# A change to a kernel

A Trainium2 kernel in raw Bass. Each change is traced through the code before it is run; then its result is given, and at the end why.

## The inputs

From the reference program:

~~~python
kernel_name = 'mk_perceiver_d1_seqx_r8_1e815f'
~~~

The reference program's inputs, by name, type and shape:

~~~text
x: float32 [64, 32, 128]
ctx_1024: float32 [64, 257, 128]
mask_Bx1xSxS2_ik1: int32 [64, 1, 32, 257]
L0_xattn_w_out: float32 [128, 128]
L0_xattn_b_out: float32 [128]
L0_attn_Wq: float32 [128, 128]
L0_attn_bq: float32 [128]
L0_attn_Wk: float32 [128, 128]
L0_attn_bk: float32 [128]
L0_attn_Wv: float32 [128, 128]
L0_attn_bv: float32 [128]
L0_attn_Wo: float32 [128, 128]
L0_attn_norm_w: float32 [8]
L0_ffn_Wr: float32 [128, 8]
L0_ffn_W1: float32 [8, 128, 512]
L0_ffn_b1: float32 [8, 512]
L0_ffn_W2: float32 [8, 512, 128]
L0_ffn_b2: float32 [8, 128]
~~~

## The kernel

This version passes the check below. Parts that the changes do not touch are left out, as marked.

~~~python
import concourse.bass as bass
from concourse import mybir
from contextlib import ExitStack
import numpy as np
B, S, D = 64, 32, 128
SK = 257
H, DH = 16, 8
# ... lines 8 to 14 stand in the diff
ETF = 6
LN_EPS = 1e-5
RMS_EPS = float(np.finfo(np.float32).eps)
XSCALE = float(np.float32(1.0) / np.sqrt(np.float32(D)))
BIG = 1.0035028776097996e22
CONST_PARTS = [("ident", P), ("head16", H), ("head4", 4), ("hsame", 32), ("causal", S), ("cos", DH), ("sin", DH),
               ("before", P), ("ones", P), ("pick", GB * P), ("diag16", 16), ("tileno", ET), ("rev", E), ("fill", NT)]
# ... lines 22 to 57 left out
def perceiver_block(nc, x, ctx, mask, w_out_t, b_out, wqkv_t, bqkv, wo_t, norm_w, wr, w1, b1, w2, b2, consts, out, xs_dram, ys_dram):
# ... lines 59 to 61 left out
    AX = mybir.AxisListType
    ds = bass.ds
    stack = ExitStack()
    with stack:
        def sb(name, shape, dt=fp32):
            return stack.enter_context(nc.sbuf_tensor(name, shape, dt))
        def sem(name):
            return stack.enter_context(nc.semaphore(name))
        def after(eng, s, value):
            if isinstance(value, int) and value <= 0:
                return
            eng.wait_ge(s, value)
        C = sb("C", [P, CONST_N])
        def const(name, rows=P):
            lo, hi = CONST_AT[name]
            return C[0:rows, lo:hi]
        ident = const("ident")
        X = sb("X", [P, NT, D])
        XB = sb("XB", [P, NT, D])
        bout_bc = sb("bout_bc", [P, D])
        wout_sb = sb("wout_sb", [P, D])
# ... lines 83 to 89 stand in the diff
        pick_bf = sb("pick_bf", [P, GB, P], bf16)
        area = [sb(f"area{k}", [P, 4096]) for k in range(2)]
        KN, PN = GB * SK, 4 * (SK + 1)
        attn_area = sb("attn_area", [P, 2 * KN + 2 * PN])
        V = [area[1][:, 2048 + 1024 * u:3072 + 1024 * u].rearrange("p (k b d) -> p k b d", k=2, b=GB) for u in range(2)]
# ... lines 95 to 99 left out
        QB = [area[0][:, 2048 * u:2048 * (u + 1)].rearrange("p (b h q) -> p b h q", b=GB, h=H) for u in range(2)]
# ... lines 101 to 106 left out
        PLS = sb("PLS", [16, P])
        VLX = sb("VLX", [16, GB, P])
        PT = [[area[1][:, 1024 * k + 512 * v:1024 * k + 512 * v + 512] for v in range(2)] for k in range(2)]
        OSB = sb("OSB", [P, 512])
# ... lines 111 to 122 stand in the diff
        QS = [attn_area[:, GB * H * S * u:GB * H * S * (u + 1)].rearrange("p (b n) -> p b n", b=GB) for u in range(2)]
        PS = [sb(f"PS{u}", [P, H * S]) for u in range(2)]
        PM = [sb(f"PM{u}", [P, H * S]) for u in range(2)]
        OM2 = [sb(f"OM2{u}", [P, 4, P]) for u in range(2)]
# ... lines 127 to 148 left out
        R = stack.enter_context(nc.psum_tensor("R", [P, 4, 512], fp32))
        T, O, M = ([stack.enter_context(nc.psum_tensor(f"T{k}", [P, 512], fp32)) for k in range(2)],
                   stack.enter_context(nc.psum_tensor("O", [P, 512], fp32)),
                   stack.enter_context(nc.psum_tensor("M", [P, 512], fp32)))
        c_in = sem("c_in"); x_in = sem("x_in"); kl_in = sem("kl_in"); vl_in = sem("vl_in"); w_in = sem("w_in"); wb_in = sem("wb_in")
        moe_in = sem("moe_in")
        v_in = [[sem(f"v_in{h}{u}") for u in range(2)] for h in range(2)]
        mk_in = [sem(f"mk_in{u}") for u in range(2)]
        ln_st = sem("ln_st"); ln_a = sem("ln_a"); ln_b = sem("ln_b"); ln_c = sem("ln_c"); ln_var = sem("ln_var"); ln_eps = sem("ln_eps"); ln_pow = sem("ln_pow"); ln_rs = sem("ln_rs")
        mh_set = sem("mh_set"); xb_ready = sem("xb_ready"); pk_ready = sem("pk_ready")
        ktl_tr = sem("ktl_tr"); ktl_all = sem("ktl_all")
        rows_done = sem("rows_done"); max_done = sem("max_done"); exp_done = sem("exp_done")
        tr0 = sem("tr0"); tr1 = sem("tr1"); ev0 = sem("ev0"); ev1 = sem("ev1"); pv_done = sem("pv_done")
        mb_ready = sem("mb_ready"); xh_ready = sem("xh_ready"); ktl_ready = sem("ktl_ready")
        kt_tr = sem("kt_tr"); kt_ready = sem("kt_ready"); qt_tr = sem("qt_tr"); qt_ready = sem("qt_ready"); qb_ready = sem("qb_ready")
        plc = sem("plc"); plt = sem("plt"); pl_ready = sem("pl_ready"); vlx_ready = sem("vlx_ready"); left_done = sem("left_done")
        rz_done = sem("rz_done"); a_ready = sem("a_ready"); zm_done = sem("zm_done"); osb_ready = sem("osb_ready"); om_ready = sem("om_ready")
# ... lines 166 to 172 stand in the diff
        y2_done = sem("y2_done"); x2_done = sem("x2_done")
        xm_ready = sem("xm_ready"); xm_tr = sem("xm_tr"); xmt_ready = sem("xmt_ready"); lg_done = sem("lg_done"); lg_tiles = sem("lg_tiles")
        dve_step = sem("dve_step"); le_in = sem("le_in"); le_ready = sem("le_ready"); oh_ready = sem("oh_ready"); cnt_done = sem("cnt_done"); slot_ready = sem("slot_ready"); te_ready = sem("te_ready")
        scattered = sem("scattered"); xc_ready = sem("xc_ready"); xs_in0 = sem("xs_in0"); xs_in1 = sem("xs_in1")
        xs_tr = sem("xs_tr"); xst_ready = sem("xst_ready"); up_done = sem("up_done"); hb_ready = sem("hb_ready"); hg_ready = sem("hg_ready")
        ht_tr = sem("ht_tr"); ht_ready = sem("ht_ready"); down_done = sem("down_done"); ys_ready = sem("ys_ready"); ys_out = sem("ys_out")
        yg_in = [sem(f"yg_in{t}") for t in range(NT)]; res_ready = sem("res_ready"); out_sent = sem("out_sent")
        block = stack.enter_context(nc.Block())
        def tiles(eng, body, count=NT):
            body(0, 0)
            body(1, 1)
            with eng.Fori(1, count // 2) as i:
                body(2 * i, 0)
                body(2 * i + 1, 1)
            if count % 2:
                body(count - 1, 0)
        def attention_stages(eng, body):
# ... lines 190 to 198 left out
            body(NT, 0, cur=False)
            body(NT + 1, 1, cur=False, mid=False)
            body(NT + 2, 0, cur=False, mid=False)
        def expert_stages(eng, body):
            def stage(j, u):
                if isinstance(j, int):
                    body(j, u, j < ET, 1 <= j <= ET, 2 <= j <= ET + 1, j >= 3)
                else:
                    body(j, u, True, True, True, True)
            for j in range(ETF):
                stage(j, j % 2)
            with eng.Fori(ETF // 2, ET // 2) as i:
                stage(2 * i, 0)
                stage(2 * i + 1, 1)
# ... lines 213 to 225 stand in the diff
        def _(sp):
            sp.dma_start(C[:, :], consts).then_inc(c_in, 16)
            sp.dma_start(X[:, :, :], x.rearrange("(t b) q d -> (b q) t d", b=GB)).then_inc(x_in, 16)
            sp.dma_start(kl_rows[:, :], ctx[:, SK - 1, :]).then_inc(kl_in, 16)
            def rows_of(v, n):
                return v.rearrange("(a n) -> a n", a=1).broadcast_to([P, n])
            def group(G, u, cur, nxt, prev):
                if nxt:
                    w = 1 - u
                    after(sp, mb_ready, G)
                    sp.dma_start(MK[w][:, :], mask[ds(4 * (G + 1), GB), 0, :, :].rearrange("b q k -> (b q) k")).then_inc(mk_in[w], 16)
                    for half in range(2):
                        after(sp, pv_done, 4 * G - 2 + 2 * half)
                        src = ctx[ds(4 * (G + 1) + 2 * half, 2), :, :]
# ... lines 240 to 242 left out
                if isinstance(G, int) and G == -1:
                    sp.dma_start(bout_bc[:, :], b_out.rearrange("(a n) -> a n", a=1).broadcast_to([P, D])).then_inc(wb_in, 16)
                    sp.dma_start(wout_sb[:, :], w_out_t).then_inc(w_in, 16)
                    sp.dma_start(wqkv_sb[:, :], wqkv_t).then_inc(bw_in, 16)
                    sp.dma_start(wo_sb[:, :], wo_t).then_inc(bw_in, 16)
                    sp.dma_start(bqkv_bc[:, :], rows_of(bqkv, 3 * D)).then_inc(bw_in, 16)
                    sp.dma_start(nw_bc[:, :], rows_of(norm_w, DH)).then_inc(bw_in, 16)
                    sp.dma_start(wr_sb[:, :], wr).then_inc(bw_in, 16)
# ... lines 251 to 253 left out
                    sp.dma_start(xs_dram.rearrange("(j p) d -> p j d", p=P), zrow[:, :].rearrange("p (a d) -> p a d", a=1).broadcast_to([P, ET, D])).then_inc(xs_zero, 16)
                    for b in range(GB):
                        sp.dma_start(VLR[4 * b:4 * b + 4, :, :],
                                     ctx.rearrange("(t b) k d -> b k t d", b=GB)[b:b + 1, SK - 1, :, :].broadcast_to([4, NT, D])).then_inc(vl_in, 16)
# ... lines 258 to 272 left out
        @block.vector
        def _(dve):
            def ln_stats(r):
# ... lines 276 to 292 stand in the diff
            dve.wait_ge(c_in, 16)
            nc.vector.tensor_copy(pick_bf[:, :, :], const("pick").rearrange("p (b n) -> p b n", b=GB)).then_inc(pk_ready, 1)
            dve.wait_ge(ktl_tr, 1)
            nc.vector.tensor_copy(KTL[:, :], T[0][:, 0:B]).then_inc(ktl_all, 1)
            dve.wait_ge(ktl_all, 1)
            nc.vector.tensor_tensor(XB[:, :, :], X[:, :, :], bout_bc[:, :].rearrange("p (a d) -> p a d", a=1).broadcast_to([P, NT, D]), ALU.add).then_inc(xb_ready, 1)
# ... lines 299 to 304 stand in the diff
                        for pair in range(2):
# ... lines 306 to 316 stand in the diff
                        nc.vector.tensor_copy(PT[1][(s + 1) % 2][:, :], T[1][:, :]).then_inc(ev1, 1)
                    if s == 0 and nxt:
                        after(dve, rows_done, 16 * G)
                        dve.wait_ge(mk_in[w], 8 * (G + 3 - w))
                        nc.vector.tensor_scalar(MB[w][:, :], MK[w][:, :], 0.0, -BIG, ALU.is_equal, ALU.mult).then_inc(mb_ready, 1)
                        nc.vector.tensor_copy(KT[w][:, :, SK - 1], KTL[:, ds(4 * (G + 1), GB)]).then_inc(ktl_ready, 1)
# ... lines 323 to 328 stand in the diff
                        dve.wait_ge(plt, G)
# ... lines 330 to 335 stand in the diff
                    if s == 1 and nxt:
                        dve.wait_ge(qt_tr, G + 2)
                        after(dve, qb_ready, 4 * (G + 1))
                        nc.vector.tensor_copy(QT[:, :], M[:, P:2 * P]).then_inc(qt_ready, 1)
                    if s == 2 and prev:
                        dve.wait_ge(zm_done, G)
                        dve.wait_ge(osb_ready, G)
# ... lines 343 to 393 stand in the diff
                    dve.wait_ge(z_done, t - 2)
                    after(dve, y2_done, t - 4)
                    nc.vector.tensor_tensor(OM2[v][:, :, :].rearrange("p h (b q) -> p b h q", b=GB), R[:, :, 0:P].rearrange("p b (h q) -> p b h q", h=4),
                                            const("head4").rearrange("p (a h c) -> p a h c", a=1, c=1).broadcast_to([P, GB, 4, S]), ALU.mult).then_inc(om2_ready, 1)
                if cur:
                    dve.wait_ge(kq_ready, t + 1)
                    after(dve, s_done, t - 1)
                    for b in (2, 3):
                        nc.vector.tensor_tensor(QS[u][:, b, :].rearrange("p (h q) -> p h q", h=H),
                                                KQ[u][:, P + b * S:P + (b + 1) * S].rearrange("p (a q) -> p a q", a=1).broadcast_to([P, H, S]),
                                                const("head16").rearrange("p (h a) -> p h a", a=1).broadcast_to([P, H, S]), ALU.mult).then_inc(qsd_ready, 1)
                if mid:
                    dve.wait_ge(ps_ready, t)
                    after(dve, z_done, t - 2)
                    nc.vector.tensor_tensor(PM[v][:, :].rearrange("p (h q) -> p h q", q=S), PS[v][:, :].rearrange("p (h q) -> p h q", q=S),
                                            const("causal").rearrange("p (a q) -> p a q", a=1).broadcast_to([P, 16, S]), ALU.mult).then_inc(pm_ready, 1)
                if end:
                    dve.wait_ge(y2_done, t - 2)
                    nc.vector.tensor_tensor(X[:, one(t - 3), :], M[:, 0:D].rearrange("p (a d) -> p a d", a=1), XB[:, one(t - 3), :], ALU.add).then_inc(x2_done, 1)
                    dve.wait_ge(x2_done, t - 2)
                    nc.vector.bn_stats(stats[:, one(t - 3), :], X[:, one(t - 3), :]).then_inc(ln_st, 1)
# ... lines 415 to 424 stand in the diff
            def step(ins):
                count[0] += 1
                ins.then_inc(dve_step, 1)
                dve.wait_ge(dve_step, count[0])
            TT, TS, RED = nc.vector.tensor_tensor, nc.vector.tensor_scalar, nc.vector.tensor_reduce
            def per_e(v):
                return v[:, :].rearrange("p (t a) -> p t a", a=1).broadcast_to([P, NT, E])
            dve.wait_ge(lg_done, NT)
            step(nc.vector.tensor_copy(LG[:, :, :], O[:, 0:NT * E].rearrange("p (t e) -> p t e", e=E)))
            step(RED(r1[:, :], LG[:, :, :], AX.X, ALU.max))
            TT(LE[:, :, :], LG[:, :, :], per_e(r1), ALU.subtract).then_inc(le_in, 1)
            dve.wait_ge(le_ready, 1)
            step(RED(r2[:, :], LP[:, :, :], AX.X, ALU.add))
            step(nc.vector.reciprocal(r1[:, :], r2[:, :]))
# ... lines 439 to 445 left out
            nc.vector.tensor_copy(SL[:, :, :], M[:, 0:NT * E].rearrange("p (t e) -> p t e", e=E)).then_inc(dve_step, 1)
# ... lines 447 to 477 left out
            def expert(j, u, cur, up, turn, down):
                v = 1 - u
                if up:
# ... lines 481 to 483 left out
                    nc.vector.tensor_tensor(HB[v][:, :].rearrange("p (a f) -> p a f", a=1), R[:, v:v + 1, :], B1[:, one(e), :], ALU.add).then_inc(hb_ready, 1)
                if down:
                    e = dve.value_load(te[0:1, one(j - 3)], min_val=0, max_val=E - 1)
                    dve.wait_ge(down_done, j - 2)
                    nc.vector.tensor_tensor(YS[:, one(j - 3), :], (O, M)[v][:, 0:D].rearrange("p (a d) -> p a d", a=1), B2[:, one(e), :], ALU.add).then_inc(ys_ready, 1)
            expert_stages(dve, expert)
            for t in range(NT):
                dve.wait_ge(yg_in[t], 16)
                nc.vector.scalar_tensor_tensor(YG[:, t, :], YG[:, t, :], pmax[:, t:t + 1], X[:, t, :], ALU.mult, ALU.add).then_inc(res_ready, 1)
        @block.scalar
        def _(act):
            def group(G, u, cur, nxt, prev):
                w = 1 - u
                for s in range(GB):
                    n = 4 * G + s
                    if s == 2 and prev:
                        act.wait_ge(left_done, G)
                        nc.scalar.activation(OSB[:, :], O[:, :], ACT.Copy).then_inc(osb_ready, 1)
                    if cur:
                        after(act, tr1, n - 1)
                        after(act, plc, n - 1)
                        for g in range(4):
                            act.wait_ge(max_done, 2 * n + g // 2 + 1)
                            nc.scalar.activation(PR[s % 2][:, g, 0:SK], R[:, g, 0:SK], ACT.Exp, bias=NM[s % 2][:, g:g + 1],
                                                 accum_out=ZS[u][:, 4 * s + g:4 * s + g + 1]).then_inc(exp_done, 1)
                    if (cur if s else prev):
                        act.wait_ge(tr0, n)
                        after(act, pv_done, n - 2)
                        nc.scalar.activation(PT[0][(s + 1) % 2][:, :], T[0][:, :], ACT.Copy).then_inc(ev0, 1)
                    if s == 0 and cur:
                        act.wait_ge(kt_tr, 2 * G + 2)
                        nc.scalar.activation(KT[u][:, 2:4, 0:2 * P], M[:, :].rearrange("p (b k) -> p b k", b=2), ACT.Copy).then_inc(kt_ready, 1)
                    if s == 3 and nxt:
# ... lines 517 to 532 stand in the diff
                    act.wait_ge(qk_tr, t + 1)
                    after(act, s_done, t - 1)
                    nc.scalar.activation(KQ[u][:, :], O[:, 0:2 * P], ACT.Copy).then_inc(kq_ready, 1)
                if mid:
                    after(act, z_done, t - 2)
                    nc.scalar.activation(VS[v][:, :].rearrange("p (a d) -> p a d", a=1), QKV[:, one(t - 1), 2 * D:3 * D], ACT.Copy).then_inc(vs_ready, 1)
                    act.wait_ge(s_done, t)
                    after(act, pm_ready, t - 2)
                    nc.scalar.activation(PS[v][:, :], T[v][:, :], ACT.Square, scale=1.0 / DH).then_inc(ps_ready, 1)
            attention_stages(act, attend)
            def router_in(t, u):
                act.wait_ge(xm_tr, t + 1)
                after(act, lg_done, t - 1)
                nc.scalar.activation(XNT[u][:, :], T[u][:, 0:P], ACT.Copy).then_inc(xmt_ready, 1)
# ... lines 547 to 549 left out
            def expert(j, u, cur, up, turn, down):
                v = 1 - u
                if cur:
                    act.wait_ge(xs_tr, j + 1)
                    after(act, up_done, j - 1)
                    nc.scalar.activation(XST[u][:, :], T[u][:, 0:P], ACT.Copy).then_inc(xst_ready, 1)
# ... lines 556 to 559 left out
                if turn:
                    act.wait_ge(ht_tr, j - 1)
                    after(act, down_done, j - 3)
                    nc.scalar.activation(HT[u][:, :, :], R[:, 2 + u, :].rearrange("p (c n) -> p c n", c=FC), ACT.Copy).then_inc(ht_ready, 1)
            expert_stages(act, expert)
        @block.gpsimd
        def _(pool):
            nc.gpsimd.memset(zrow[:, :], 0.0).then_inc(zr_set, 1)
# ... lines 568 to 574 stand in the diff
            pool.wait_ge(vl_in, 64)
            def group(G, u, cur, nxt, prev):
                w = 1 - u
                for s in range(GB):
                    n = 4 * G + s
                    if cur:
                        pool.wait_ge(exp_done, 4 * n + 4)
                        nc.gpsimd.tensor_tensor(PLG[u][:, 4 * s:4 * s + 4], PR[s % 2][:, :, SK - 1], const("ones")[:, 0:4], ALU.mult).then_inc(plc, 1)
                    if s == 0 and prev:
                        nc.gpsimd.tensor_tensor(VLX[:, :, :].rearrange("p b (g c) -> p b g c", g=4),
# ... lines 585 to 590 stand in the diff
                            after(pool, rows_done, 16 * G)
                        for b in (2 * s - 4, 2 * s - 3):
                            nc.gpsimd.tensor_tensor(QB[w][:, b, :, :],
# ... lines 594 to 622 stand in the diff
                    for b in (0, 1):
                        nc.gpsimd.tensor_tensor(QS[u][:, b, :].rearrange("p (h q) -> p h q", h=H),
# ... lines 625 to 632 stand in the diff
                nc.gpsimd.indirect_dma_start(xs_dram, bass.IndirectOffsetOnAxis(ap=slot[:, t:t + 1].bitcast(u32), axis=0), XB[:, t, :], None).then_inc(scattered, 16)
            pool.wait_ge(xs_in0, 16)
            def expert(j, u, cur, up, turn, down):
                if cur:
                    if isinstance(j, int) and j == ETF - 1:
                        pool.wait_ge(xs_in1, 16)
                    after(pool, xs_tr, j - 1)
                    nc.gpsimd.tensor_tensor(XC[u][:, :].rearrange("p (a d) -> p a d", a=1), XS[:, one(j), :],
                                            const("ones").rearrange("p (a d) -> p a d", a=1), ALU.mult).then_inc(xc_ready, 1)
# ... lines 642 to 646 left out
        def _(pe):
            pe.wait_ge(c_in, 16)
            pe.wait_ge(kl_in, 16)
            nc.tensor.transpose(T[0][:, 0:B], kl_rows[:, :], ident[0:B, 0:B]).then_inc(ktl_tr, 1)
# ... lines 651 to 653 left out
            def group(G, u, cur, nxt, prev):
                w = 1 - u
                for s in range(GB):
                    n = 4 * G + s
                    if cur:
# ... lines 659 to 661 left out
                        if s in (0, 2):
                            pe.wait_ge(kt_ready, 2 * G + 1 + s // 2)
                        pe.wait_ge(qb_ready, n + 1)
                        for g in range(4):
                            after(pe, exp_done, 4 * n - 3 + g)
                            nc.tensor.matmul(R[:, g, 0:SK], QB[u][:, s, 4 * g:4 * g + 4, :], KT[u][:, s, :], start=True, stop=False)
                            nc.tensor.matmul(R[:, g, 0:SK], pick_bf[:, s, :], MB[u][:, :], start=False, stop=True).then_inc(rows_done, 1)
# ... lines 669 to 688 left out
                    if s == 0 and cur:
                        pe.wait_ge(v_in[1][u], 16 * (G + 2 - u))
                        for b in range(2):
                            for kt in range(2):
                                last = nc.tensor.transpose(M[:, (2 * b + kt) * P:(2 * b + kt + 1) * P], V[u][:, kt, b + 2, :], ident)
                        last.then_inc(kt_tr, 1)
                    if s == 3 and nxt:
                        after(pe, x1_done, G)
                        if not prev:
                            pe.wait_ge(qt_ready, G + 2)
                        pe.wait_ge(v_in[0][w], 16 * (G + 3 - w))
                        for b in range(2):
                            for kt in range(2):
# ... lines 702 to 707 stand in the diff
                            pe.wait_ge(x1_done, G - 1)
# ... lines 709 to 714 stand in the diff
                    if s == 2 and prev:
# ... lines 716 to 721 stand in the diff
                    if (cur if s >= 2 else prev):
                        pe.wait_ge(ev0, n - 1)
                        pe.wait_ge(ev1, n - 1)
                        if s == 2 and prev:
# ... lines 726 to 728 left out
                        for kt in range(2):
                            for g in range(4):
                                last = nc.tensor.matmul(O[32 * g:32 * g + 32, b * P:(b + 1) * P], vv[:, kt, b, 32 * g:32 * g + 32],
# ... lines 732 to 756 stand in the diff
                if mid:
                    pe.wait_ge(kq_ready, t)
                    after(pe, ps_ready, t - 2)
                    pe.wait_ge(qsd_ready, 2 * t)
                    pe.wait_ge(qsp_ready, 2 * t)
                    for b in range(GB):
                        last = nc.tensor.matmul(T[v][32 * b:32 * b + 32, :], KQ[v][:, 32 * b:32 * b + 32], QS[v][:, b, :], start=True, stop=True)
                    last.then_inc(s_done, 1)
                zs = (isinstance(t, int) and 2 <= t <= NT + 1) or not isinstance(t, int)
# ... lines 766 to 771 left out
                if end:
                    for h in range(4):
                        last = nc.tensor.matmul(M[:, 0:D], OM2[v][:, h, :], wo_sb[:, :], start=(h == 0), stop=(h == 3))
                    last.then_inc(y2_done, 1)
                if zs:
                    for b in range(GB):
                        for g in range(4):
                            last = nc.tensor.matmul(R[32 * g:32 * g + 32, b, 0:P], VS[u][32 * b:32 * b + 32, 32 * g:32 * g + 32],
# ... lines 780 to 782 left out
            def logits(t, u):
                pe.wait_ge(xmt_ready, t + 1)
                nc.tensor.matmul(O[:, ds(E * t, E)], XNT[u][:, :], wr_sb[:, :], start=True, stop=True).then_inc(lg_done, 1)
# ... lines 786 to 792 stand in the diff
            logits(NT - 1, 1)
            pe.wait_ge(oh_ready, 1)
            onehot = OH[:, :, :].rearrange("p t e -> p (t e)")
            nc.tensor.matmul(M[:, 0:NT * E], const("before"), onehot, start=True, stop=True)
            nc.tensor.matmul(T[0][:, 0:NT * E], const("ones"), onehot, start=True, stop=True).then_inc(cnt_done, 1)
            pe.wait_ge(wexp_in, 96)
            pe.wait_ge(te_ready, 1)
            def expert(j, u, cur, up, turn, down):
                v = 1 - u
                if cur:
                    pe.wait_ge(xc_ready, j + 1)
                    after(pe, xst_ready, j - 1)
                    nc.tensor.transpose(T[u][:, 0:P], XC[u][:, :], ident).then_inc(xs_tr, 1)
                if up:
# ... lines 807 to 809 left out
                    nc.tensor.matmul(R[:, v, :], XST[v][:, :], W1S[:, one(e), :], start=True, stop=True).then_inc(up_done, 1)
# ... lines 811 to 852 left out
~~~

## The check

Each version is built for the chip and then run in the instruction-level simulator with its race detector on. The run must end, and the outputs must be finite and agree with the reference within bounds. A version can fail by a data race, a semaphore race, a deadlock, NaN or inf, wrong values, a read of memory that it has not written, or a refusal by the build. The simulator fills memory that was never written with NaN and refuses most reads of bytes that still belong to an earlier tile.

## Change 1, to the kernel above

~~~diff
--- before.py
+++ after.py
@@ -8,7 +8,6 @@
 P = 128
 GB = P // S
 NT = B // GB
-TC = 4
 E, F = 8, 512
 FC = F // P
 ET = (B * S) // P + E - 1
@@ -83,7 +82,7 @@
         stats = sb("stats", [P, NT, 6])
         s1 = sb("s1", [P, NT]); s2 = sb("s2", [P, NT]); s3 = sb("s3", [P, NT]); s4 = sb("s4", [P, NT]); s5 = sb("s5", [P, NT])
         mean = sb("mean", [P, NT]); var = sb("var", [P, NT]); rstd = sb("rstd", [P, NT])
-        mhalf = sb("mhalf", [P, NT])
+        mhalf = sb("mhalf", [P, 2 * H])
         kl_rows = sb("kl_rows", [B, D])
         KTL = sb("KTL", [P, B])
         VLR = sb("VLR", [16, NT, D])
@@ -111,12 +110,11 @@
         OM = sb("OM", [P, 4, P])
         wqkv_sb = sb("wqkv_sb", [P, 3 * D]); bqkv_bc = sb("bqkv_bc", [P, 3 * D]); wo_sb = sb("wo_sb", [P, D]); nw_bc = sb("nw_bc", [P, DH])
         cosw = sb("cosw", [P, DH]); sinw = sb("sinw", [P, DH])
-        XN = [sb(f"XN{u}", [P, D]) for u in range(2)]
+        XN = sb("XN", [P, D]); XM = [sb(f"XM{u}", [P, D]) for u in range(2)]
         XNT = [sb(f"XNT{u}", [P, P]) for u in range(2)]
         QKV = sb("QKV", [P, NT, 3 * D])
-        SQ = area[0][:, :].rearrange("p (t n) -> p t n", t=NT)
-        QKC = area[1][:, :].rearrange("p (t n) -> p t n", t=NT)
-        MS = sb("MS", [P, NT * 2 * H]); RN = sb("RN", [P, NT * 2 * H]); RT = sb("RT", [P, NT * 2 * H])
+        SQ = sb("SQ", [P, 2 * D]); QKC = sb("QKC", [P, 2 * D]); SN = sb("SN", [P, 2 * D])
+        MQ = sb("MQ", [P, 2 * H]); MS = sb("MS", [P, 2 * H]); RN = sb("RN", [P, 2 * H])
         QKR = [sb(f"QKR{u}", [P, 2 * D]) for u in range(2)]
         VS = [sb(f"VS{u}", [P, D]) for u in range(2)]
         KQ = [sb(f"KQ{u}", [P, 2 * P]) for u in range(2)]
@@ -166,7 +164,7 @@
         y_done = sem("y_done"); x1_done = sem("x1_done")
         bw_in = sem("bw_in"); wexp_in = sem("wexp_in"); zr_set = sem("zr_set"); xs_zero = sem("xs_zero"); cw_ready = sem("cw_ready")
         xn_ready = sem("xn_ready"); xn_tr = sem("xn_tr"); xnt_ready = sem("xnt_ready"); qkv_done = sem("qkv_done"); qkv_ready = sem("qkv_ready"); xr_ready = sem("xr_ready")
-        sq_ready = sem("sq_ready"); ms_sum = sem("ms_sum"); ms_ready = sem("ms_ready"); rt_ready = sem("rt_ready"); rn_step = sem("rn_step"); qkn_ready = sem("qkn_ready")
+        sq_ready = sem("sq_ready"); ms_sum = sem("ms_sum"); ms_ready = sem("ms_ready"); rn_ready = sem("rn_ready"); rot_ready = sem("rot_ready"); qkn_ready = sem("qkn_ready")
         sin_ready = sem("sin_ready"); cos_ready = sem("cos_ready")
         qkr_ready = sem("qkr_ready"); vs_ready = sem("vs_ready"); qk_tr = sem("qk_tr"); kq_ready = sem("kq_ready"); qsd_ready = sem("qsd_ready"); qsp_ready = sem("qsp_ready")
         s_done = sem("s_done"); ps_ready = sem("ps_ready"); pm_ready = sem("pm_ready"); z_done = sem("z_done"); om2_ready = sem("om2_ready")
@@ -213,13 +211,17 @@
             for j in range(ET // 2 * 2, ET + 3):
                 stage(j, j % 2)
         def groups(eng, body):
-            body(-1, 1, False, True, False)
-            body(0, 0, True, True, False)
-            with eng.Fori(0, (NT - 2) // 2) as i:
-                body(2 * i + 1, 1, True, True, True)
-                body(2 * i + 2, 0, True, True, True)
-            body(NT - 1, 1, True, False, True)
-            body(NT, 0, False, False, True)
+            def stage(G):
+                body(G, G % 2, 0 <= G < NT, -1 <= G < NT - 1, 1 <= G <= NT)
+            for G in range(-1, 5):
+                stage(G)
+            with eng.Fori(0, (NT - 6) // 2) as i:
+                body(2 * i + 5, 1, True, True, True)
+                body(2 * i + 6, 0, True, True, True)
+            for G in range(NT - 1, NT + 4):
+                stage(G)
+        def behind(G, lag):
+            return not isinstance(G, int) or 0 <= G - lag < NT
         def one(expr):
             return ds(expr, 1)
         @block.sync
@@ -276,17 +278,19 @@
                 if r == 0:
                     for t in range(NT):
                         nc.vector.bn_stats(stats[:, t, :], X[:, t, :]).then_inc(ln_st, 1)
-                dve.wait_ge(ln_st, NT * (r + 1))
-                me, ve, mo, vo = (stats[:, :, k] for k in (1, 2, 4, 5))
-                nc.vector.tensor_tensor(s1[:, :], me, mo, ALU.add).then_inc(ln_a, 1)
-                nc.vector.tensor_tensor(s2[:, :], me, mo, ALU.subtract).then_inc(ln_a, 1)
-                nc.vector.tensor_tensor(s3[:, :], ve, vo, ALU.add).then_inc(ln_a, 1)
-                dve.wait_ge(ln_a, 3 * (r + 1))
-                nc.vector.tensor_scalar(mean[:, :], s1[:, :], 0.5, None, ALU.mult).then_inc(ln_b, 1)
-                nc.vector.tensor_tensor(s4[:, :], s2[:, :], s2[:, :], ALU.mult).then_inc(ln_b, 1)
-                nc.vector.tensor_scalar(s5[:, :], s3[:, :], 1.0 / D, LN_EPS, ALU.mult, ALU.add).then_inc(ln_b, 1)
-                dve.wait_ge(ln_b, 3 * (r + 1))
-                nc.vector.scalar_tensor_tensor(var[:, :], s4[:, :], 0.25, s5[:, :], ALU.mult, ALU.add).then_inc(ln_var, 1)
+                ln_moments(ds(0, NT), NT * (r + 1), 0 if r == 0 else NT + 1)
+            def ln_moments(t, seen, before):
+                dve.wait_ge(ln_st, seen)
+                me, ve, mo, vo = (stats[:, t, k] for k in (1, 2, 4, 5))
+                nc.vector.tensor_tensor(s1[:, t], me, mo, ALU.add).then_inc(ln_a, 1)
+                nc.vector.tensor_tensor(s2[:, t], me, mo, ALU.subtract).then_inc(ln_a, 1)
+                nc.vector.tensor_tensor(s3[:, t], ve, vo, ALU.add).then_inc(ln_a, 1)
+                dve.wait_ge(ln_a, 3 * before + 3)
+                nc.vector.tensor_scalar(mean[:, t], s1[:, t], 0.5, None, ALU.mult).then_inc(ln_b, 1)
+                nc.vector.tensor_tensor(s4[:, t], s2[:, t], s2[:, t], ALU.mult).then_inc(ln_b, 1)
+                nc.vector.tensor_scalar(s5[:, t], s3[:, t], 1.0 / D, LN_EPS, ALU.mult, ALU.add).then_inc(ln_b, 1)
+                dve.wait_ge(ln_b, 3 * before + 3)
+                nc.vector.scalar_tensor_tensor(var[:, t], s4[:, t], 0.25, s5[:, t], ALU.mult, ALU.add).then_inc(ln_var, 1)
             dve.wait_ge(x_in, 16)
             ln_stats(0)
             dve.wait_ge(wb_in, 16)
@@ -299,6 +303,11 @@
             dve.wait_ge(ln_rs, 1)
             def group(G, u, cur, nxt, prev):
                 w = 1 - u
+                if isinstance(G, int) and G == 2:
+                    dve.wait_ge(bw_in, 80)
+                    nc.vector.tensor_tensor(cosw[:, :], const("cos"), nw_bc[:, :], ALU.mult).then_inc(cw_ready, 1)
+                    nc.vector.tensor_tensor(sinw[:, :], const("sin"), nw_bc[:, :], ALU.mult).then_inc(cw_ready, 1)
+                    dve.wait_ge(cw_ready, 2)
                 for s in range(GB):
                     n = 4 * G + s
                     if cur:
@@ -306,11 +315,15 @@
                             dve.wait_ge(rows_done, 4 * n + 2 * pair + 2)
                             nc.vector.tensor_reduce(NM[s % 2][:, 2 * pair:2 * pair + 2], R[:, 2 * pair:2 * pair + 2, 0:SK],
                                                     AX.X, ALU.max, negate=True).then_inc(max_done, 1)
+                    if s == 1 and behind(G, 3):
+                        dve.wait_ge(qkv_done, G - 2)
+                        nc.vector.tensor_tensor(QKV[:, one(G - 3), :], M[:, 0:3 * D].rearrange("p (a n) -> p a n", a=1), bqkv_bc[:, :].rearrange("p (a n) -> p a n", a=1), ALU.add).then_inc(qkv_ready, 1)
                     if s == 3 and prev:
                         dve.wait_ge(y_done, G)
                         nc.vector.tensor_tensor(X[:, one(G - 1), :], M[:, 0:D].rearrange("p (a d) -> p a d", a=1), XB[:, one(G - 1), :], ALU.add).then_inc(x1_done, 1)
                         dve.wait_ge(x1_done, G)
                         nc.vector.bn_stats(stats[:, one(G - 1), :], X[:, one(G - 1), :]).then_inc(ln_st, 1)
+                        ln_moments(one(G - 1), NT + G, G)
                     if (cur if s else prev):
                         dve.wait_ge(tr1, n)
                         after(dve, pv_done, n - 2)
@@ -323,6 +336,32 @@
                         after(dve, qt_tr, G + 1)
                         nc.vector.tensor_scalar(XH[:, :], X[:, one(G + 1), :], mean[:, one(G + 1)], rstd[:, one(G + 1)],
                                                 ALU.subtract, ALU.mult).then_inc(xh_ready, 1)
+                    if s == 0 and behind(G, 2):
+                        dve.wait_ge(ln_rs, G)
+                        nc.vector.tensor_scalar(XN[:, :], X[:, one(G - 2), :], mean[:, one(G - 2)], rstd[:, one(G - 2)], ALU.subtract, ALU.mult).then_inc(xn_ready, 1)
+                        dve.wait_ge(xn_ready, G - 1)
+                        nc.vector.tensor_tensor(XB[:, one(G - 2), :], X[:, one(G - 2), :], XN[:, :].rearrange("p (a d) -> p a d", a=1), ALU.add).then_inc(xr_ready, 1)
+                    if s == 0 and behind(G, 4):
+                        dve.wait_ge(rn_ready, G - 3)
+                        after(dve, sin_ready, G - 4)
+                        qk = QKV[:, one(G - 4), 0:2 * D].rearrange("p a (n d) -> p (a n) d", d=DH)
+                        qkc = QKC[:, :].rearrange("p (n d) -> p n d", d=DH)
+                        nc.vector.tensor_tensor(qkc, qk, RN[:, :].rearrange("p (n a) -> p n a", a=1).broadcast_to([P, 2 * H, DH]), ALU.mult).then_inc(qkn_ready, 1)
+                        dve.wait_ge(qkn_ready, G - 3)
+                        nc.vector.tensor_tensor(qk, qkc, cosw[:, :].rearrange("p (a d) -> p a d", a=1).broadcast_to([P, 2 * H, DH]), ALU.mult).then_inc(cos_ready, 1)
+                    if s == 2 and behind(G, 4):
+                        dve.wait_ge(sin_ready, G - 3)
+                        dve.wait_ge(cos_ready, G - 3)
+                        qk = QKV[:, one(G - 4), 0:2 * D].rearrange("p a (n two) -> p a n two", two=2)
+                        sn = SN[:, :].rearrange("p (a n two) -> p a n two", a=1, two=2)
+                        for odd in range(2):
+                            nc.vector.tensor_tensor(qk[:, :, :, odd], qk[:, :, :, odd], sn[:, :, :, 1 - odd], ALU.add).then_inc(rot_ready, 1)
+                    if s == 2 and behind(G, 3):
+                        dve.wait_ge(sq_ready, G - 2)
+                        nc.vector.tensor_reduce(MQ[:, :], SQ[:, :].rearrange("p (n d) -> p n d", d=DH), AX.X, ALU.add).then_inc(ms_sum, 1)
+                        dve.wait_ge(ms_sum, G - 2)
+                        after(dve, rn_ready, G - 3)
+                        nc.vector.tensor_scalar(MS[:, :], MQ[:, :], 1.0 / DH, RMS_EPS, ALU.mult, ALU.add).then_inc(ms_ready, 1)
                     if s == 1 and prev:
                         dve.wait_ge(exp_done, 16 * G)
                         nc.vector.reciprocal(RZ[:, :], ZS[w][:, :]).then_inc(rz_done, 1)
@@ -330,6 +369,11 @@
                         if nxt:
                             dve.wait_ge(qt_tr, G + 2)
                         nc.vector.tensor_copy(PLS[:, :], M[0:16, 0:P]).then_inc(pl_ready, 1)
+                    if s == 1 and behind(G, 2):
+                        dve.wait_ge(xn_tr, G - 1)
+                        after(dve, qkv_done, G - 2)
+                        nc.vector.tensor_copy(XNT[0][:, :], M[:, 2 * P:3 * P]).then_inc(xnt_ready, 1)
+                    if s == 1 and prev:
                         dve.wait_ge(rz_done, G)
                         nc.vector.tensor_tensor(A[:, :, :], RZ[:, :].rearrange("p (n a) -> p n a", a=1).broadcast_to([P, 16, 32]),
                                                 const("hsame").rearrange("p (a n) -> p a n", a=1).broadcast_to([P, 16, 32]), ALU.mult).then_inc(a_ready, 1)
@@ -343,51 +387,6 @@
                         nc.vector.tensor_tensor(OM[:, :, :].rearrange("p h (b q) -> p b h q", b=GB), OSB[:, :].rearrange("p (b h q) -> p b h q", b=GB, h=4),
                                                 M[:, :].rearrange("p (b h q) -> p b h q", b=GB, h=4), ALU.mult).then_inc(om_ready, 1)
             groups(dve, group)
-            dve.wait_ge(x1_done, NT)
-            ln_stats(1)
-            dve.wait_ge(ln_rs, 2)
-            dve.wait_ge(bw_in, 80)
-            nc.vector.tensor_tensor(cosw[:, :], const("cos"), nw_bc[:, :], ALU.mult).then_inc(cw_ready, 1)
-            nc.vector.tensor_tensor(sinw[:, :], const("sin"), nw_bc[:, :], ALU.mult).then_inc(cw_ready, 1)
-            def project_in(t, u):
-                after(dve, xn_tr, t - 1)
-                nc.vector.tensor_scalar(XN[u][:, :], X[:, one(t), :], mean[:, one(t)], rstd[:, one(t)], ALU.subtract, ALU.mult).then_inc(xn_ready, 1)
-                dve.wait_ge(xn_ready, t + 1)
-                nc.vector.tensor_tensor(XB[:, one(t), :], X[:, one(t), :], XN[u][:, :].rearrange("p (a d) -> p a d", a=1), ALU.add).then_inc(xr_ready, 1)
-                if not (isinstance(t, int) and t < 2):
-                    projected(t - 2, u)
-            def projected(t, u):
-                dve.wait_ge(qkv_done, t + 1)
-                nc.vector.tensor_tensor(QKV[:, one(t), :], R[:, u:u + 1, 0:3 * D], bqkv_bc[:, :].rearrange("p (a n) -> p a n", a=1), ALU.add).then_inc(qkv_ready, 1)
-            tiles(dve, project_in)
-            projected(NT - 2, 0)
-            projected(NT - 1, 1)
-            hd = "p (n d) -> p n d"
-            for c in range(NT // TC):
-                dve.wait_ge(sq_ready, c + 1)
-                nc.vector.tensor_reduce(RN[:, TC * 2 * H * c:TC * 2 * H * (c + 1)], SQ[:, TC * c:TC * (c + 1), :].rearrange("p t n -> p (t n)").rearrange(hd, d=DH), AX.X, ALU.add).then_inc(ms_sum, 1)
-            dve.wait_ge(ms_sum, NT // TC)
-            nc.vector.tensor_scalar(MS[:, :], RN[:, :], 1.0 / DH, RMS_EPS, ALU.mult, ALU.add).then_inc(ms_ready, 1)
-            dve.wait_ge(rt_ready, 1)
-            nc.vector.reciprocal(RN[:, :], RT[:, :]).then_inc(rn_step, 1)
-            dve.wait_ge(rn_step, 1)
-            nc.vector.tensor_tensor(RT[:, :], RN[:, :], RN[:, :], ALU.mult).then_inc(rn_step, 1)
-            dve.wait_ge(rn_step, 2)
-            nc.vector.tensor_tensor(RT[:, :], RT[:, :], MS[:, :], ALU.mult).then_inc(rn_step, 1)
-            dve.wait_ge(rn_step, 3)
-            nc.vector.tensor_scalar(RT[:, :], RT[:, :], -0.5, 1.5, ALU.mult, ALU.add).then_inc(rn_step, 1)
-            dve.wait_ge(rn_step, 4)
-            nc.vector.tensor_tensor(RN[:, :], RN[:, :], RT[:, :], ALU.mult).then_inc(rn_step, 1)
-            dve.wait_ge(rn_step, 5)
-            for c in range(NT // TC):
-                nc.vector.tensor_tensor(QKC[:, TC * c:TC * (c + 1), :].rearrange("p t (n d) -> p t n d", d=DH),
-                                        QKV[:, TC * c:TC * (c + 1), 0:2 * D].rearrange("p t (n d) -> p t n d", d=DH),
-                                        RN[:, 2 * H * TC * c:2 * H * TC * (c + 1)].rearrange("p (t n a) -> p t n a", t=TC, a=1).broadcast_to([P, TC, 2 * H, DH]),
-                                        ALU.mult).then_inc(qkn_ready, 1)
-                dve.wait_ge(qkn_ready, c + 1)
-                nc.vector.tensor_tensor(QKV[:, TC * c:TC * (c + 1), 0:2 * D].rearrange("p t (n d) -> p t n d", d=DH),
-                                        QKC[:, TC * c:TC * (c + 1), :].rearrange("p t (n d) -> p t n d", d=DH),
-                                        cosw[:, :].rearrange("p (a b d) -> p a b d", a=1, b=1).broadcast_to([P, TC, 2 * H, DH]), ALU.mult).then_inc(cos_ready, 1)
             def attend(t, u, first=False, cur=True, mid=True, end=True):
                 v = 1 - u
                 if end:
@@ -415,10 +414,10 @@
             attention_stages(dve, attend)
             dve.wait_ge(x2_done, NT)
             ln_stats(2)
-            dve.wait_ge(ln_rs, 3)
+            dve.wait_ge(ln_rs, NT + 2)
             def routed_in(t, u):
                 after(dve, xm_tr, t - 1)
-                nc.vector.tensor_scalar(XN[u][:, :], X[:, one(t), :], mean[:, one(t)], rstd[:, one(t)], ALU.subtract, ALU.mult).then_inc(xm_ready, 1)
+                nc.vector.tensor_scalar(XM[u][:, :], X[:, one(t), :], mean[:, one(t)], rstd[:, one(t)], ALU.subtract, ALU.mult).then_inc(xm_ready, 1)
                 nc.vector.tensor_scalar(XB[:, one(t), :], X[:, one(t), :], mean[:, one(t)], rstd[:, one(t)], ALU.subtract, ALU.mult).then_inc(xm_ready, 1)
             tiles(dve, routed_in)
             count = [0]
@@ -517,16 +516,6 @@
                         act.wait_ge(kt_tr, 2 * G + 3)
                         nc.scalar.activation(KT[w][:, 0:2, 0:2 * P], M[:, :].rearrange("p (b k) -> p b k", b=2), ACT.Copy).then_inc(kt_ready, 1)
             groups(act, group)
-            def transposed(t, u):
-                act.wait_ge(xn_tr, t + 1)
-                after(act, qkv_done, t - 1)
-                nc.scalar.activation(XNT[u][:, :], T[u][:, 0:P], ACT.Copy).then_inc(xnt_ready, 1)
-            tiles(act, transposed)
-            for c in range(NT // TC):
-                act.wait_ge(qkv_ready, TC * (c + 1))
-                nc.scalar.activation(SQ[:, TC * c:TC * (c + 1), :], QKV[:, TC * c:TC * (c + 1), 0:2 * D], ACT.Square).then_inc(sq_ready, 1)
-            act.wait_ge(ms_ready, 1)
-            nc.scalar.activation(RT[:, :], MS[:, :], ACT.Sqrt).then_inc(rt_ready, 1)
             def attend(t, u, first=False, cur=True, mid=True, end=True):
                 v = 1 - u
                 if cur:
@@ -568,7 +557,7 @@
             nc.gpsimd.memset(mhalf[:, :], -0.5).then_inc(mh_set, 1)
             pool.wait_ge(mh_set, 1)
             pool.wait_ge(ln_var, 1)
-            nc.gpsimd.tensor_tensor(s4[:, :], var[:, :], mhalf[:, :], ALU.pow).then_inc(ln_pow, 1)
+            nc.gpsimd.tensor_tensor(s4[:, :], var[:, :], mhalf[:, 0:NT], ALU.pow).then_inc(ln_pow, 1)
             pool.wait_ge(ln_pow, 1)
             nc.gpsimd.tensor_scalar(rstd[:, :], s4[:, :], XSCALE, None, ALU.mult).then_inc(ln_rs, 1)
             pool.wait_ge(c_in, 16)
@@ -585,6 +574,15 @@
                                                 VLR[:, one(G - 1), :].rearrange("p a (g c) -> p a g c", g=4).broadcast_to([16, GB, 4, 32]),
                                                 const("diag16", 16).rearrange("p (b g a) -> p b g a", b=GB, a=1).broadcast_to([16, GB, 4, 32]),
                                                 ALU.mult).then_inc(vlx_ready, 1)
+                    if s == 0 and behind(G, 4):
+                        pool.wait_ge(qkn_ready, G - 3)
+                        after(pool, rot_ready, 2 * (G - 4))
+                        nc.gpsimd.tensor_tensor(SN[:, :].rearrange("p (n d) -> p n d", d=DH), QKC[:, :].rearrange("p (n d) -> p n d", d=DH),
+                                                sinw[:, :].rearrange("p (a d) -> p a d", a=1).broadcast_to([P, 2 * H, DH]), ALU.mult).then_inc(sin_ready, 1)
+                    if s == 1 and behind(G, 3):
+                        pool.wait_ge(qkv_ready, G - 2)
+                        after(pool, ms_sum, G - 3)
+                        nc.gpsimd.tensor_tensor(SQ[:, :].rearrange("p (a n) -> p a n", a=1), QKV[:, one(G - 3), 0:2 * D], QKV[:, one(G - 3), 0:2 * D], ALU.mult).then_inc(sq_ready, 1)
                     if s >= 2 and nxt:
                         if s == 2:
                             pool.wait_ge(qt_ready, G + 2)
@@ -594,29 +592,24 @@
                                                     QT[:, b * S:(b + 1) * S].rearrange("p (a q) -> p a q", a=1).broadcast_to([P, H, S]),
                                                     const("head16").rearrange("p (h a) -> p h a", a=1).broadcast_to([P, H, S]),
                                                     ALU.mult).then_inc(qb_ready, 1)
+                if prev:
+                    pool.wait_ge(ln_var, G + 1)
+                    nc.gpsimd.tensor_tensor(rstd[:, one(G - 1)], var[:, one(G - 1)], mhalf[:, 0:1], ALU.pow).then_inc(ln_rs, 1)
+                if behind(G, 3):
+                    pool.wait_ge(ms_ready, G - 2)
+                    after(pool, qkn_ready, G - 3)
+                    nc.gpsimd.tensor_tensor(RN[:, :], MS[:, :], mhalf[:, :], ALU.pow).then_inc(rn_ready, 1)
             groups(pool, group)
-            pool.wait_ge(ln_var, 2)
-            nc.gpsimd.tensor_tensor(rstd[:, :], var[:, :], mhalf[:, :], ALU.pow).then_inc(ln_rs, 1)
-            pool.wait_ge(cw_ready, 2)
-            flat = "p t (n d) -> p (t n) d"
-            for c in range(NT // TC):
-                pool.wait_ge(qkn_ready, c + 1)
-                nc.gpsimd.tensor_tensor(SQ[:, TC * c:TC * (c + 1), :].rearrange(flat, d=DH), QKC[:, TC * c:TC * (c + 1), :].rearrange(flat, d=DH),
-                                        sinw[:, :].rearrange("p (a d) -> p a d", a=1).broadcast_to([P, TC * 2 * H, DH]), ALU.mult).then_inc(sin_ready, 1)
-            pool.wait_ge(sin_ready, NT // TC)
-            pool.wait_ge(cos_ready, NT // TC)
-            def rotate(t, u):
+            pool.wait_ge(rot_ready, 2 * NT)
+            def rotated(t, u):
                 after(pool, qk_tr, t - 1)
-                r = QKR[u][:, :].rearrange("p (a n two) -> p a n two", a=1, two=2)
-                c = QKV[:, one(t), 0:2 * D].rearrange("p a (n two) -> p a n two", two=2)
-                sn = SQ[:, one(t), :].rearrange("p a (n two) -> p a n two", two=2)
-                for odd in range(2):
-                    nc.gpsimd.tensor_tensor(r[:, :, :, odd], c[:, :, :, odd], sn[:, :, :, 1 - odd], ALU.add).then_inc(qkr_ready, 1)
+                nc.gpsimd.tensor_tensor(QKR[u][:, :].rearrange("p (a n) -> p a n", a=1), QKV[:, one(t), 0:2 * D],
+                                        const("ones")[:, 0:1].rearrange("p (a n) -> p a n", a=1).broadcast_to([P, 1, 2 * D]), ALU.mult).then_inc(qkr_ready, 1)
             def attend(t, u, first=False, cur=True, mid=True, end=True):
                 if first:
-                    rotate(0, 0)
+                    rotated(0, 0)
                 if cur and not (isinstance(t, int) and t == NT - 1):
-                    rotate(t + 1, 1 - u)
+                    rotated(t + 1, 1 - u)
                 if cur:
                     pool.wait_ge(kq_ready, t + 1)
                     after(pool, s_done, t - 1)
@@ -625,8 +618,8 @@
                                                 KQ[u][:, P + b * S:P + (b + 1) * S].rearrange("p (a q) -> p a q", a=1).broadcast_to([P, H, S]),
                                                 const("head16").rearrange("p (h a) -> p h a", a=1).broadcast_to([P, H, S]), ALU.mult).then_inc(qsp_ready, 1)
             attention_stages(pool, attend)
-            pool.wait_ge(ln_var, 3)
-            nc.gpsimd.tensor_tensor(rstd[:, :], var[:, :], mhalf[:, :], ALU.pow).then_inc(ln_rs, 1)
+            pool.wait_ge(ln_var, NT + 2)
+            nc.gpsimd.tensor_tensor(rstd[:, :], var[:, :], mhalf[:, 0:NT], ALU.pow).then_inc(ln_rs, 1)
             pool.wait_ge(xs_zero, 16)
             pool.wait_ge(slot_ready, 1)
             for t in range(NT):
@@ -702,6 +695,8 @@
                                 last = nc.tensor.transpose(M[:, (2 * b + kt) * P:(2 * b + kt + 1) * P], V[w][:, kt, b, :], ident)
                         last.then_inc(kt_tr, 1)
                     if s == 1:
+                        if behind(G, 3):
+                            pe.wait_ge(qkv_ready, G - 2)
                         if cur:
                             pe.wait_ge(kt_ready, 2 * G + 2)
                         elif prev:
@@ -709,6 +704,9 @@
                     if s == 1 and nxt:
                         pe.wait_ge(xh_ready, G + 2)
                         nc.tensor.transpose(M[:, P:2 * P], XH[:, :], ident).then_inc(qt_tr, 1)
+                    if s == 1 and behind(G, 2):
+                        pe.wait_ge(xn_ready, G - 1)
+                        nc.tensor.transpose(M[:, 2 * P:3 * P], XN[:, :], ident).then_inc(xn_tr, 1)
                     if s == 1 and prev:
                         pe.wait_ge(plc, 4 * G)
                         nc.tensor.transpose(M[0:16, 0:P], PLG[w][:, :], ident).then_inc(plt, 1)
@@ -716,6 +714,8 @@
                         pe.wait_ge(a_ready, G)
                         if nxt:
                             pe.wait_ge(qt_ready, G + 2)
+                        if behind(G, 2):
+                            pe.wait_ge(xnt_ready, G - 1)
                         for b in range(GB):
                             last = nc.tensor.transpose(M[:, b * P:(b + 1) * P], A[:, 4 * b:4 * b + 4, :], ident)
                         last.then_inc(zm_done, 1)
@@ -732,25 +732,20 @@
                                                         PT[kt][s % 2][:, g * P:(g + 1) * P], start=(b == 0 and kt == 0), stop=False,
                                                         skip_group_check=True)
                         last.then_inc(pv_done, 1)
+                    if s == 0 and behind(G, 3):
+                        if isinstance(G, int) and G == 3:
+                            pe.wait_ge(bw_in, 80)
+                        pe.wait_ge(xnt_ready, G - 2)
+                        if cur:
+                            pe.wait_ge(kt_ready, 2 * G + 2)
+                        else:
+                            pe.wait_ge(x1_done, min(G - 1, NT))
+                        nc.tensor.matmul(M[:, 0:3 * D], XNT[0][:, :], wqkv_sb[:, :], start=True, stop=True).then_inc(qkv_done, 1)
             groups(pe, group)
-            pe.wait_ge(bw_in, 80)
-            def project_out(t, u):
-                pe.wait_ge(xnt_ready, t + 1)
-                after(pe, qkv_ready, t - 1)
-                nc.tensor.matmul(R[:, u, 0:3 * D], XNT[u][:, :], wqkv_sb[:, :], start=True, stop=True).then_inc(qkv_done, 1)
-            def project(t, u):
-                pe.wait_ge(xn_ready, t + 1)
-                after(pe, xnt_ready, t - 1)
-                nc.tensor.transpose(T[u][:, 0:P], XN[u][:, :], ident).then_inc(xn_tr, 1)
-                if not (isinstance(t, int) and t == 0):
-                    project_out(t - 1, 1 - u)
-            tiles(pe, project)
-            project_out(NT - 1, 1)
-            pe.wait_ge(qkv_ready, NT)
             def attend(t, u, first=False, cur=True, mid=True, end=True):
                 v = 1 - u
                 if cur:
-                    pe.wait_ge(qkr_ready, 2 * (t + 1))
+                    pe.wait_ge(qkr_ready, t + 1)
                     after(pe, kq_ready, t)
                     nc.tensor.transpose(O[:, 0:P], QKR[u][:, D:2 * D], ident)
                     nc.tensor.transpose(O[:, P:2 * P], QKR[u][:, 0:D], ident).then_inc(qk_tr, 1)
@@ -786,7 +781,7 @@
             def route(t, u):
                 pe.wait_ge(xm_ready, 2 * t + 1)
                 after(pe, xmt_ready, t - 1)
-                nc.tensor.transpose(T[u][:, 0:P], XN[u][:, :], ident).then_inc(xm_tr, 1)
+                nc.tensor.transpose(T[u][:, 0:P], XM[u][:, :], ident).then_inc(xm_tr, 1)
                 if not (isinstance(t, int) and t == 0):
                     logits(t - 1, 1 - u)
             tiles(pe, route)
~~~

### Trace

**Step 1. Hunks in order.**
- `TC` goes; `mhalf` becomes `[P, 2 * H]` = [128,32].
- `XN` becomes one tile and `XM` (two) is new. `SQ`, `QKC` leave `area`; `SN`, `MQ` are new; `MS`, `RN` shrink to 32 columns; `RT` goes.
- Semaphores `rt_ready`, `rn_step` go; `rn_ready`, `rot_ready` come.
- `groups` now runs G = -1..19, with `behind`.
- DVE: `ln_moments` per tile; cosw/sinw at G == 2; QKV add, XN/XB, QKC/cos, rotation, MQ/MS and XNT copy inside groups; the old phase goes; final `ln_rs` wait is NT + 2; router uses `XM`.
- ACT: transposed, Square and Sqrt go.
- Pool: SN, SQ, rstd and RN in groups; `rotated` replaces `rotate`.
- PE: new waits on bank M, XN transpose into M[2P:3P], QKV matmul into M[0:384]; `qkr_ready` wait is t + 1; route reads `XM`.

**Step 2. Space and loop cover.** Removed: three 512-column tiles (6144 B). Added: three of 1024 B, 3 × 128 B, 512 B for XN/XM and 64 B for mhalf. SBUF use falls. `stage` covers -1..4, the Fori has (16-6)//2 = 5 trips giving 5..14, then 15..19. Parity u matches G % 2, and every lag up to 4 is valid for 5..14. At 17..19 cur, nxt and prev are all false, so only the `behind` parts run.

**Step 3. LayerNorm counts.** Does `3 * before + 3` hold? The first pass leaves ln_a = 3, ln_b = 3, ln_var = 1. G=1 waits for 6, G=16 for 51, the last pass (before = 17) for 54 = 3·18. ln_st is 16, then NT + G, then 48. Pool waits ln_var G+1: 2 at G=1. ln_rs is then G+1. DVE waits `ln_rs, G` in the next group: 2 at G=2, the increment for tile 0; 17 at G=17 for tile 15. The end is 18 = NT + 2. Counts agree.

**Step 4. mean and rstd reuse.** Could tile G-1's new mean destroy one still needed? XH at group G reads column G+1 and the overwrite is of column G-1, whose XH was made at G-2. Pool's rstd write follows `ln_var, G + 1`, which DVE raises later still. s4, which Pool read in the first pass, is covered by `dve.wait_ge(ln_rs, 1)`.

**Step 5. Bank M, middle trip G=7.** PE s=0: kt transposes fill M, ACT copies them. The QKV matmul waits `kt_ready, 2 * G + 2` = 16 and `xnt_ready, G - 2` = 5 (tile 4, copied in group 6), then writes M[0:384]. At s=1 PE waits `qkv_ready, G - 2` = 5 before any M transpose; DVE's add waits `qkv_done` 5. Then QT, XN and PLG transposes are issued. Does a DVE read overlap a PE write in the bank? PLS waits plt, raised by the last of the three; the Trainium skill's TensorE page says MATMULs complete in program order, so all three are done. The XNT and QT copies come after it on DVE. At s=2 PE waits a_ready, qt_ready and xnt_ready before rewriting M. No collision is left.

**Step 6. M at the ends.** G=3: xnt_ready 1 (from G=2), bw_in 80 = 5 × 16, kt_ready 8. G=16: `min(15, 16)` = 15, x1 of group 15, the last reader of M. G=17: xnt 15, x1_done 16; at s=1 qkv_ready 15, then the XN transpose of tile 15 after xn_ready 16. G=18: xnt 16, qkv 16. At G=17, s=2 has no M write, so the missing zm wait is harmless.

**Step 7. XN and XNT.** XN for tile G-2 is overwritten one group later; DVE has already waited `xn_tr, G - 1` at s=1. The XB add waits its own xn_ready. XNT[0] is rewritten after `qkv_done, G - 2`, the previous tile's matmul. XB[G-2] was last needed for X in group G-1, and DVE waited `x1_done` right after that add.

**Step 8. RMS and rotation chain.** First trips: G=3 gives sq 1, ms_sum 1, ms 1, rn 1. G=4 waits rn 1, QKC gives qkn 1, cos 1; Pool SN gives sin 1; s=2 rotates, rot 2. G=5 writes QKC after sin 1, SN after rot 2, SQ after ms_sum 2, MS after rn 2. RN for tile G-3 waits `qkn_ready, G - 3`, its earlier reader. The in-place cos write follows Pool's SQ read, closed by `sq_ready` at group G-1. Last: G=19 rotates tile 15, rot = 32. Pool reads sinw only after qkn_ready, which follows DVE's `cw_ready, 2`. Each even element takes the odd neighbour's sine product, as the old `rotate` did.

**Step 9. Deadlock.** DVE G s=0 waits ln_rs and rn_ready from the end of Pool's group G-1. That needs exp_done of G-1, ln_var and ms_ready of G-1, all fed by DVE G-1. PE's s=0 QKV matmul needs ACT's KT copy of s=0, which needs max_done of s=0, from DVE before its new waits. PE s=1 waits qkv_ready after its rows_done matmuls, which DVE's reduces need first. No printed cycle.

**Step 10. Removed waits.** ACT no longer waits qkv_ready, yet VS reads QKV[.., 2D:3D]. Before it ACT waits qk_tr, behind PE's qkr_ready, behind Pool's `rot_ready, 2 * NT`, behind DVE's adds. Closed by that chain. PE's `qkv_ready, NT` went, but G=18 waits 16. qkr_ready is one per tile and PE asks t + 1. Omitted lines in SP's block could use altered semaphores; they are not printed.

**Step 11. Operands.** Pool touches only SBUF: SN, SQ, RN, rstd, QKR. DVE's adds take one PSUM input. The matmul output is 384 fp32 columns, inside one bank. `ones[:, 0:1]` broadcasts to [P,1,256]. One form is unusual: `"p a (n d) -> p (a n) d"` on a QKV slice with row step 384 and 256 columns. With a = 1 it is a plain 32 × 8 walk; whether the builder accepts merging the size-one dimension is not shown. Dynamic indices in the Fori grow in number as well.

**Step 12. Weighing.** No fault appears in the printed lines. The riskiest new access is the QKV matmul into M between ACT's KT copy and the s=1 transposes; `pe.wait_ge(kt_ready, 2 * G + 2)` and `pe.wait_ge(qkv_ready, G - 2)` close its two sides. Remaining risk is a builder refusal or an unseen wait. The forecast is a pass.

Verdict before the run: it passes the check (chance of passing: 82 in 100).

### Result

The version passed the check.

## Why change 1 passed

A near version failed with a data race:

~~~text
PsumBankConflict: PSUM bank conflict (core 0): DVE READ(M) and the earlier PE WRITE(M) both use PSUM bank 7, partitions 0-31, and nothing orders them: the earlier instruction is PE instruction #1919 and engine DVE is only synchronized with PE instructions through #1918.
Prior Instruction I-4782 :  PE Matmult wait:S[xnt_ready]>=15 out=[dt.float32@M_set:[[512, 128], [1, 384]]] in=[dt.float32@wqkv_sb_set:[[384, 128], [1, 384]], dt.float32@XNT0_set:[[128, 128], [1, 128]]] start_tensor_calc=True stop_tensor_calc=True tile_size=(128, 128) tile_position=(0, 0)  update:S[qkv_done]++1
[cut]
~~~

From that version to this one:

~~~diff
--- before.py
+++ after.py
@@ -739,6 +739,6 @@
                         if cur:
                             pe.wait_ge(kt_ready, 2 * G + 2)
-                        elif prev:
-                            pe.wait_ge(x1_done, G - 1)
+                        else:
+                            pe.wait_ge(x1_done, min(G - 1, NT))
                         nc.tensor.matmul(M[:, 0:3 * D], XNT[0][:, :], wqkv_sb[:, :], start=True, stop=True).then_inc(qkv_done, 1)
             groups(pe, group)
~~~

The place most easily broken is the tail of bank M. `groups` now runs past G = 16. At G = 17 `cur` and `prev` are both false, yet `behind(G, 3)` still lets PE issue the QKV matmul for tile 14 into M[0:384].

DVE's group-16 s == 3 add still reads `M[:, 0:D]` for tile 15 and then raises x1_done to 16. `pe.wait_ge(x1_done, min(G - 1, NT))` asks for min(16, 16) = 16, so the matmul follows that read. At G = 18 it asks for min(17, 16) = 16, a count that can be reached.

The near version had `elif prev:` there, which is false at G = 17, so nothing held the matmul behind that read; its `xnt_ready` wait does not cover it. Its message fits: a PE Matmult with `wait:S[xnt_ready]>=15`, which is G - 2 at G = 17, writes 384 columns of M, and a DVE READ(M) is synchronized only through the PE instruction before it. That the read is the tile 15 add is likely; the cut message does not print it.

The message states the rule as a PSUM bank conflict with no ordering. The Trainium skill's PSUM page likewise has two engines kept apart by bank and 32-partition quadrant.

In a middle trip `kt_ready, 2 * G + 2` and `qkv_ready, G - 2` hold the two sides. Behaviour on a chip: not run.

The trace in hindsight. Step 6 decided the case: it took the wait through G = 17 and recorded "x1_done 16", which is exactly what the near version lacked. Step 12 named the middle-trip side of the same matmul as riskiest; its two lines do close that side, but the near run shows the tail as the edge that broke.

The result settles the doubts left open in steps 11 and 12 for this check: the build accepts merging the size-one dimension in `"p a (n d) -> p (a n) d"`, and no left-out wait or altered SP line caused a failure. Steps 9 and 10 rested partly on left-out PE and SP lines.

To carry over. When work is moved into a pipelined loop and extra drain trips are added, evaluate every conditional wait on a shared PSUM bank at the first drain trip, where the `cur` and `prev` flags are both false but the lagged writer still runs.
